# A change to a kernel

A Trainium2 kernel in raw Bass. Each change is traced through the code before it is run; then its result is given, and at the end why.

## The inputs

The reference program's inputs, by name, type and shape:

~~~text
L0_attn_a_hidden_states: float32 [4, 256, 512]
L0_attn_a_w_attn: float32 [512, 1536]
L0_attn_a_b_attn: float32 [1536]
L0_attn_a_w_proj: float32 [512, 512]
L0_attn_a_b_proj: float32 [512]
L0_attn_b_w_gate: float32 [1376, 512]
L0_attn_b_w_up: float32 [1376, 512]
L0_attn_b_w_down: float32 [512, 1376]
L0_ffn_gate_w: float32 [513, 3]
L0_ffn_gate_b: float32 [3]
L0_ffn_w1: float32 [3, 512, 512]
L0_ffn_b1: float32 [3, 512]
L0_ffn_w2: float32 [3, 512, 512]
L0_ffn_b2: float32 [3, 512]
~~~

## The kernel

This version passes the check below. Parts that the changes do not touch are left out, as marked.

~~~python
from contextlib import ExitStack
from typing import NamedTuple
import numpy as np
import concourse.bass as bass
from concourse import mybir
F32 = mybir.dt.float32
F32R = mybir.dt.float32r
BF16 = mybir.dt.bfloat16
U16 = mybir.dt.uint16
I32 = mybir.dt.int32
ALU = mybir.AluOpType
ACT = mybir.ActivationFunctionType
# ... lines 13 to 29 left out
def need(eng, signal, step, k):
    if signal.count(step, k) > 0:
        eng.wait_ge(signal.sem, signal.count(step, k))
# ... lines 33 to 72 left out
class MLPSignals(NamedTuple):
# ... lines 74 to 84 left out
    mask: Signal
# ... lines 86 to 94 left out
def bf16_parts(a, n):
    out = []
    for _ in range(n):
        top = (a.astype(np.float32).view(np.uint32) & 0xFFFF0000).view(np.float32)
        out.append((top.view(np.uint32) >> 16).astype(np.uint16))
        a = a - top.astype(np.float64)
# ... lines 101 to 114 left out
def build(nc, x_in, w_attn, b_attn, w_proj, b_proj, w_gate, w_up, w_down,
          gate_w, gate_b, w1_in, b1_in, w2_in, b2_in, k_alibi, q_alibi, out):
    B, S, D = x_in.shape
# ... lines 118 to 120 left out
    T = B * S // P
    TB = S // P
    E = w1_in.shape[0]
    I = w_gate.shape[1]
# ... lines 125 to 140 left out
    with ExitStack() as ctx:
# ... lines 142 to 147 left out
        def sb(name, shape, dt, offset=None):
# ... lines 149 to 151 left out
            if offset is None:
# ... lines 153 to 214 left out
        W = 4 * KC * D * E
        LATE = 2 * W
        FFN_AT = LATE + W
        FFN_SIZE = 41344
        G_AT = FFN_AT + FFN_SIZE
        H_AT = G_AT + W
# ... lines 221 to 264 left out
        w2_first = split_weight("w2_first", W, LATE)
        w1_second = split_weight("w1_second", G_AT, H_AT)
# ... lines 267 to 328 left out
        ps = ctx.enter_context(nc.psum_tensor("ps", [P, 8, 512], F32))
# ... lines 330 to 376 left out
        group = GroupSignals(scaled=sig("route_scaled", 2), sums=sig("route_sums", 1), taken=sig("route_taken", 1),
# ... lines 378 to 380 left out
        route1 = Route(*rows1, [group, group.later(1)])
        route2 = Route(*rows1.later(T), [group.later(2), group.later(3)])
# ... lines 383 to 389 left out
        mlp = MLPSignals(row=sig("mlp_row", 1), hT_ps=sig("mlp_hT_ps", 1), hT=sig("mlp_hT", 2),
                         hT_low=sig("mlp_hT_low", 1), gate=sig("mlp_gate", 1), up=sig("mlp_up", 2),
                         silu=sig("mlp_silu", 1), size=sig("mlp_size", 1), probe=sig("mlp_probe", 2 + 3 * len(STEPS)),
                         pick=sig("mlp_pick", 7), check=sig("mlp_check", 1), mask=sig("mlp_mask", 2), prod=sig("mlp_prod", 2),
# ... lines 394 to 397 left out
        w1_high, w1_low, w2_high, w2_low = (sig(n, E) for n in ("w1_high", "w1_low", "w2_high", "w2_low"))
# ... lines 399 to 412 left out
        HT_BANK, Y_BANK, AT_BANK = 6, 7, (4, 5)
        FIRST_HT_BANKS = (5, 4)
        FIRST_W2 = (2, 0, 1)
        PROD_BANK = (6, 4, 3)
        CHECK_BANK = 7
        gate_ps = ps[:, 0:3, :].rearrange("p b n -> p (b n)")[:, 0:I]
        up_ps = ps[:, 3:6, :].rearrange("p b n -> p (b n)")[:, 0:I]
        check_ps = ps[0:1, CHECK_BANK, 0:1]
# ... lines 421 to 441 left out
        def _(sp):
# ... lines 443 to 513 left out
            load_experts(w2_in, w2_first[0], w2_here, FIRST_W2)
# ... lines 515 to 523 left out
            load_experts(w1_in, w1_second[0], w1_here, range(E))
# ... lines 525 to 533 left out
        def _(pool):
# ... lines 535 to 591 left out
            def scale_route(norm, route, k):
                first, last = GROUPS[k]
                ts = slice(first * TB, last * TB)
                need(pool, norm.rstd, last * TB - 1, 3)
                need(pool, route.mag, last * TB - 1, 1)
                nc.gpsimd.tensor_tensor(abs_n[:, ts], abs_sum[:, ts], ln_rstd[:, ts],
                                        ALU.mult).then_inc(route.groups[k].scaled.sem, 1)
                need(pool, route.logit, last * TB - 1, E)
                nc.gpsimd.tensor_tensor(logits_n[:, ts, :], logits[:, ts, :],
                                        ln_rstd[:, ts].unsqueeze(2).broadcast_to([P, (last - first) * TB, E]),
                                        ALU.mult).then_inc(route.groups[k].scaled.sem, 1)
            def weight_low(weight, w_high, w_low, use, e):
                need(pool, w_high, use, e + 1)
                raw, low, high = weight
                for c in range(KC):
                    last = nc.gpsimd.tensor_tensor(low[:, e, c], raw[:, e, c], high[:, e, c].bitcast(F32),
                                                   ALU.subtract)
                last.then_inc(w_low.sem, 1)
# ... lines 610 to 621 left out
            scale_route(norm2, route1, 0)
            for t in range((B - 2) * TB, T):
                norm_rstd(norm2, t)
            scale_route(norm2, route1, 1)
# ... lines 626 to 636 left out
            for n in range(T):
# ... lines 638 to 641 left out
                if n == T - 3:
                    scale_route(norm4, route2, 0)
                elif n == T - 2:
                    weight_low(w1_second, w1_high, w1_low, 1, 0)
            norm_rstd(norm4, T - 1)
            scale_route(norm4, route2, 1)
        @block.scalar
        def _(act):
# ... lines 650 to 686 left out
                    nc.scalar.activation(abs_junk[:, :], gate_v[:, 0:D, e], ACT.Copy,
                                         accum_out=gate_sum[:, e:e + 1]).then_inc(gate_ok, 1)
                    act.wait_ge(gate_ok, e + 1)
                nc.scalar.mul(gate_mean[:, :], gate_sum[:, :], -1.0 / D).then_inc(gate_ok, 1)
                act.wait_ge(gate_ok, E + 1)
                for e in range(E):
                    nc.scalar.activation(gate_v[:, 0:D, e], gate_v[:, 0:D, e], ACT.Identity,
                                         bias=gate_mean[:, e:e + 1]).then_inc(gate_ok, 1)
            def second_weights(w2, use, es=range(E)):
                for e in es:
                    weight_high(w2, w2_here, w2_high, use, e)
            def attend(b):
                for g in range(NG):
                    need(act, sT_ps, b, g + 1)
                    if g >= 2:
# ... lines 702 to 711 stand in the diff
                    for n in range(2):
                        normal_row(norm2, n, ffn1.row)
                    for n in range(2):
                        ffn_turned(ffn1, n, FIRST_HT_BANKS[n])
                if b >= 1:
                    magnitudes(norm2, route1, (b - 1) * TB + 1)
            def magnitudes(norm, route, t):
                need(act, norm.stat, t, 2)
                need(act, route.mag, t - 1, 1)
                nc.scalar.activation(abs_junk[:, :], x_sb[:, t, :], ACT.Abs, scale=-1.0, bias=ln_moments[:, t, 0:1],
                                     accum_out=abs_sum[:, t:t + 1]).then_inc(route.mag.sem, 1)
            def normal_row(norm, n, done):
                need(act, norm.rstd, n, 3)
                nc.scalar.activation(h_cur[:, n % 2, :], x_sb[:, n, :], ACT.Identity, scale=ln_rstd[:, n:n + 1],
                                     bias=ln_shift[:, n:n + 1]).then_inc(done.sem, 1)
# ... lines 727 to 787 left out
            for e in range(E):
                weight_high(w1_first, w1_here, w1_high, 0, e)
# ... lines 790 to 792 left out
            def ffn_act(ffn, norm, route, ending):
                for n in range(1, T + 2):
# ... lines 795 to 799 left out
                    if n < T and (n > 1 or ffn is ffn2):
# ... lines 801 to 813 left out
            def to_mlp(n):
# ... lines 815 to 817 left out
                        normal_row(norm3, row, mlp.row)
                    act.wait_ge(wg_here, 32)
                    for c in range(KC):
                        nc.scalar.copy(wg_hi[:, c], wg_raw[:, c]).then_inc(wg_high, 1)
                elif n == T + 1:
                    need(act, ffn1.mix, T - 1, 5)
                    need(act, ffn1.pre, T - 1, 2)
                    for c in range(KC):
                        nc.scalar.copy(wg_end_hi[c][:, :], wg_end_raw[:, c, :]).then_inc(wg_end_high, 1)
                    for row in range(3):
                        mlp_row(row)
            def mlp_row(n):
                need(act, mlp.hT_ps, n, 1)
                high, low, whole = turned(n)
                row_ps = ps[:, row_bank(n), :].rearrange("p (c t) -> p c t", c=KC)
                nc.scalar.copy(high, row_ps).then_inc(mlp.hT.sem, 1)
# ... lines 834 to 839 stand in the diff
            second_weights(w2_first, 0, FIRST_W2[1:])
            ffn_act(ffn1, norm2, route1, to_mlp)
            def sizes(n):
                rows, size = size_rows(n)
                if n == 0:
                    act.wait_ge(first_gate, 1)
                    nc.scalar.activation(rows[:, 0:IM], gate_ps[:, 0:IM], ACT.Silu).then_inc(first_silu, 1)
                need(act, mlp.gate, n, 1)
                need(act, mlp.prod, n - 2, 2)
                part = slice(IM if n == 0 else 0, I)
                nc.scalar.activation(rows[:, part], gate_ps[:, part], ACT.Silu).then_inc(mlp.silu.sem, 1)
                if n == 0:
                    act.wait_ge(first_silu, 1)
                need(act, mlp.silu, n, 1)
                nc.scalar.activation(size[:, :], rows[:, :], ACT.Abs,
# ... lines 855 to 873 left out
            for n in range(T):
# ... lines 875 to 882 left out
                if n >= 2:
                    magnitudes(norm4, route2, n - 2)
            route_exp(route2.groups[0], *GROUPS[0])
            for e in range(E):
                if e == E - 1:
                    need(act, mlp.prod, T - 2, 2)
                weight_high(w1_second, w1_here, w1_high, 1, e)
# ... lines 890 to 897 left out
            second_weights(w2_second, 1, range(E - 1))
            act.wait_ge(wd_read, 1)
            second_weights(w2_second, 1, (E - 1,))
            ffn_act(ffn2, norm4, route2, lambda n: None)
        @block.vector
        def _(dve):
# ... lines 904 to 943 left out
            def residue(b, f):
# ... lines 945 to 949 left out
                for i in range(2):
                    last = nc.vector.scalar_tensor_tensor(
# ... lines 952 to 976 left out
            def attend(b):
                def normalise(g):
                    need(dve, oTr_ps, b, g + 1)
                    o = work[g % 2][:, S:2 * S].rearrange("p (j h e) -> p j h e", j=TB, h=G)
                    nc.vector.reciprocal(rden[:, g % 2, :].rearrange("p (j h) -> p j h", j=TB),
                                         o[:, :, :, HD]).then_inc(rden_ok.sem, 1)
                    need(dve, rden_ok, b, g + 1)
                    scale = rden[:, g % 2, :].rearrange("p (j h) -> p j h", j=TB).unsqueeze(3)
                    nc.vector.tensor_tensor(
                        o_tok[:, :, g * G * HD:(g + 1) * G * HD].rearrange("p j (h d) -> p j h d", h=G),
                        o[:, :, :, 0:HD], scale.broadcast_to([P, TB, G, HD]), ALU.mult).then_inc(norm_ok.sem, 1)
                for g in range(NG):
                    need(dve, pv_ps, b, g + 1)
                    nc.vector.tensor_copy(outT[:, g % 2, :], work[g % 2][:, 0:S]).then_inc(outT_ok.sem, 1)
                    if g >= 1:
                        normalise(g - 1)
                    if b >= 1 and g < 2:
                        norm_stats(norm2, (b - 1) * TB + g)
# ... lines 995 to 1007 stand in the diff
                            i = (2, 4, 6, 7).index(g)
                            logit_row(route1, (b - 1) * TB + i // E, i % E)
                    elif b >= 2 and g >= 2:
                        logit_row(route1, (b - 1) * TB + (g - 2) // E, (g - 2) % E)
                    if b + 2 < B and g == 3:
                        if b == 0:
                            dve.wait_ge(x_rest, 16)
                        ln_moments_of(b + 2)
                    elif b + 2 < B and g == 5:
                        ln_rows(b + 2)
                normalise(NG - 1)
                if b == 1:
                    for e in (1, 2):
                        logit_row(route1, (b - 1) * TB + 1, e)
            def x_plus(b, j):
# ... lines 1023 to 1030 left out
            def logit_row(route, t, e):
                need(dve, route.logit, t, e)
                if t == 0 and e == 0:
                    dve.wait_ge(gate_ok, 2 * E + 1)
                nc.vector.scalar_tensor_tensor(out=junk[:, :], in0=x_sb[:, t, :], scalar=1.0,
                                               in1=gate_v[:, 0:D, e], op0=ALU.mult, op1=ALU.mult,
                                               accum_out=logits[:, t, e:e + 1]).then_inc(route.logit.sem, 1)
            def logit_rows(route, t):
                for e in range(E):
                    logit_row(route, t, e)
# ... lines 1041 to 1080 left out
            def steady(b, g):
                if g == 0:
                    value(b, 0)
                elif g == 1:
# ... lines 1085 to 1087 left out
                elif g == 2:
                    turned_heads_low(b - 1, 1)
                    value(b, 1)
                elif g == 3:
                    for j in range(TB):
                        turned_rows_low(b + 1, j)
                elif g == 5:
                    residue(b + 1, 0)
                elif g == 6:
# ... lines 1097 to 1106 left out
            class Router:
                def __init__(self, route, k, bank, column):
                    self.route, self.group = route, route.groups[k]
                    self.first, self.last = GROUPS[k]
                    self.nb = self.last - self.first
                    self.t0, self.t1 = self.first * TB, self.last * TB
                    self.nt = self.t1 - self.t0
                    self.sums = ps[:, bank, column:column + (2 + E) * self.nb]
                def post(self, ins):
                    links[0] += 1
                    ins.then_inc(route_chain, 1)
                def link(self, ins):
                    self.post(ins)
                    dve.wait_ge(route_chain, links[0])
                def row(self, i, n):
                    return tiny[:, i, 0:n]
                def tiles(self, i):
                    return self.row(i, self.nt * E).rearrange("p (b j e) -> p b j e", b=self.nb, j=TB)
                def take_sums(self):
                    need(dve, self.group.sums, 0, 1)
                    nc.vector.tensor_copy(self.row(1, (2 + E) * self.nb), self.sums).then_inc(self.group.taken.sem, 1)
                def scores(self):
                    nb, nt, row, link, post = self.nb, self.nt, self.row, self.link, self.post
                    tt, ts = nc.vector.tensor_tensor, nc.vector.tensor_scalar
                    need(dve, self.group.taken, 0, 1)
                    vis, text_ = row(1, nb), row(1, 2 * nb)[:, nb:2 * nb]
                    ahead = row(1, (2 + E) * nb)[:, 2 * nb:].rearrange("p (b e) -> p b e", b=nb)
                    link(ts(row(2, nb), vis, 1.0 / (VISION * D), 1e-8, ALU.mult, ALU.add))
                    link(nc.vector.reciprocal(row(3, nb), row(2, nb)))
                    link(nc.vector.scalar_tensor_tensor(out=row(4, nb), in0=text_, scalar=1.0 / ((S - VISION) * D),
                                                        in1=row(3, nb), op0=ALU.mult, op1=ALU.mult))
                    rg = row(5, nb * E).rearrange("p (b e) -> p b e", b=nb)
                    link(tt(rg, row(4, nb).unsqueeze(2).broadcast_to([P, nb, E]),
                            gate_v[:, D:D + 1, :].broadcast_to([P, nb, E]), ALU.mult))
                    link(tt(rg, rg, gate_bias[:, :].unsqueeze(1).broadcast_to([P, nb, E]), ALU.add))
                    self.token = row(6, nb * E).rearrange("p (b e) -> p b e", b=nb)
                    post(tt(self.token, ahead, rg, ALU.add))
                    need(dve, self.group.scaled, 0, 2)
                    link(tt(self.tiles(7), logits_n[:, self.t0:self.t1, :].rearrange("p (b j) e -> p b j e", b=nb),
                            rg.unsqueeze(2).broadcast_to([P, nb, TB, E]), ALU.add))
                    lg = row(7, nt * E).rearrange("p (t e) -> p t e", t=nt)
                    link(nc.vector.tensor_reduce(row(8, nt), lg, AX.X, ALU.max))
                    tt(row(0, nt * E).rearrange("p (t e) -> p t e", t=nt), lg,
                       row(8, nt).unsqueeze(2).broadcast_to([P, nt, E]),
                       ALU.subtract).then_inc(self.group.shifted.sem, 1)
                def ranks(self):
                    nb, row, link, post = self.nb, self.row, self.link, self.post
                    tt, ts = nc.vector.tensor_tensor, nc.vector.tensor_scalar
                    token = self.token
                    first_beats = row(11, 2 * nb).rearrange("p (b e) -> p b e", b=nb)
                    second_beats = row(12, nb)
                    post(tt(first_beats, token[:, :, 0:1].broadcast_to([P, nb, 2]), token[:, :, 1:3], ALU.is_ge))
                    link(tt(second_beats, token[:, :, 1], token[:, :, 2], ALU.is_ge))
                    rank = row(13, nb * E).rearrange("p (b e) -> p b e", b=nb)
                    post(nc.vector.scalar_tensor_tensor(out=rank[:, :, 0], in0=first_beats[:, :, 0], scalar=-1.0,
                                                        in1=first_beats[:, :, 1], op0=ALU.mult, op1=ALU.subtract))
                    post(tt(rank[:, :, 1], first_beats[:, :, 0], second_beats, ALU.subtract))
                    link(tt(rank[:, :, 2], first_beats[:, :, 1], second_beats, ALU.add))
                    self.has = row(14, 3 * nb * E).rearrange("p (s b e) -> p s b e", s=3, b=nb)
                    link(tt(self.has, rank.unsqueeze(1).broadcast_to([P, 3, nb, E]),
                            rank_of[:, :, :].unsqueeze(2).broadcast_to([P, 3, nb, E]), ALU.is_equal))
                    link(nc.vector.tensor_copy(experts[:, 0, self.first:self.last], self.has[:, 2, :, 0]))
# ... lines 1169 to 1177 stand in the diff
                    top = row(15, 2 * nt).rearrange("p (s t) -> p s t", s=2)
                    post(nc.vector.tensor_reduce(total, ex, AX.X, ALU.add))
                    post(nc.vector.tensor_reduce(least, ex, AX.X, ALU.min))
                    link(nc.vector.tensor_reduce(top[:, 0, :], ex, AX.X, ALU.max))
                    link(tt(two, total, least, ALU.subtract))
                    post(tt(top[:, 1, :], two, top[:, 0, :], ALU.subtract))
                    link(nc.vector.scalar_tensor_tensor(out=part, in0=total, scalar=1e-8, in1=two,
# ... lines 1185 to 1190 stand in the diff
                            (post if j < TB - 1 else link)(
                                tt(shares[s][:, :, j, :], top[:, s, j::TB].unsqueeze(2).broadcast_to([P, nb, E]),
                                   self.has[:, s, :, :], ALU.mult))
                def middle_weights(self):
                    nb, t0, t1, link, post = self.nb, self.t0, self.t1, self.link, self.post
                    tt, ts = nc.vector.tensor_tensor, nc.vector.tensor_scalar
                    shares = [coef[:, t0:t1, :].rearrange("p (b j) e -> p b j e", b=nb), self.tiles(16)]
                    link(tt(shares[0], shares[0], shares[1], ALU.add))
                    for s, out_expert in ((0, 0), (1, 2)):
                        post(tt(coef_mid[:, s, t0:t1].rearrange("p (b j) -> p b j", b=nb), shares[0][:, :, :, 1],
                                self.has[:, 2, :, out_expert].unsqueeze(2).broadcast_to([P, nb, TB]), ALU.mult))
                    dve.wait_ge(route_chain, links[0])
                    ts(coef_half[:, t0:t1], coef[:, t0:t1, 2], 0.5, None, ALU.mult).then_inc(self.group.coef.sem, 1)
            def low_part(dst, high, bank, signal):
                nc.vector.tensor_tensor(dst, ps[:, bank, :].rearrange("p (c t) -> p c t", c=KC),
                                        high.bitcast(F32), ALU.subtract).then_inc(signal.sem, 1)
            def weight_low(weight, w_high, w_low, use, e, place):
                need(dve, w_high, use, place + 1)
                raw, low, high = weight
                nc.vector.tensor_tensor(low[:, e], raw[:, e], high[:, e].bitcast(F32),
                                        ALU.subtract).then_inc(w_low.sem, 1)
# ... lines 1212 to 1214 left out
            router = Router(route1, 0, 7, 0)
            def last(g):
                if g == 0:
                    value(B - 1, 0)
                elif g == 1:
                    turned_heads_low(B - 2, 0)
                elif g == 2:
                    turned_heads_low(B - 2, 1)
                    value(B - 1, 1)
                elif g == 6:
                    router.take_sums()
            maxima(B - 1, last)
            for e in range(E):
                weight_low(w1_first, w1_high, w1_low, 0, e, e)
# ... lines 1229 to 1235 left out
            for e in range(2, 2 + E):
                logit_row(route1, (B - 2) * TB + e // E, e % E)
# ... lines 1238 to 1256 left out
            def second_bias(ffn, route, n):
                x = x_sb[:, n, :]
                if n == 0:
                    dve.wait_ge(b2_here, 16 if ffn is ffn1 else 32)
# ... lines 1261 to 1271 left out
            def finish(ffn, route, n, after):
# ... lines 1273 to 1282 left out
                if after is not None:
                    norm_stats(after, n)
            def ffn_dve(ffn, route, after, weights, rest, ending):
                router = Router(route, 1, HT_BANK, 0)
                for n in range(1, T + 2):
# ... lines 1288 to 1291 left out
                    if n < T and (n > 1 or ffn is ffn2):
# ... lines 1293 to 1295 left out
                    if n == 1:
                        weights()
                    if n == 2:
                        rest()
                        logit_rows(route, T - 2)
# ... lines 1301 to 1306 left out
                    if n == 2:
                        logit_rows(route, T - 1)
                    elif n == 3:
                        router.take_sums()
                        router.scores()
                        router.ranks()
                    elif n == 4:
                        router.weights()
                        router.middle_weights()
                    if n < T:
                        mix(ffn, route, n, 0)
            def second_weights(w2, use):
                for e in range(E):
                    weight_low(w2, w2_high, w2_low, use, e, e)
# ... lines 1321 to 1330 left out
            def first_w2_low(place):
                weight_low(w2_first, w2_high, w2_low, 0, FIRST_W2[place], place)
            first_w2_low(0)
            mix(ffn1, route1, 0, 0)
# ... lines 1335 to 1339 left out
            ffn_dve(ffn1, route1, norm3, lambda: first_w2_low(2), lambda: logit_row(route1, (B - 2) * TB + 1, 2),
                    gate_low)
            def search(n):
                k = [0]
                def link(ins):
                    ins.then_inc(mlp.pick.sem, 1)
                    k[0] += 1
                    need(dve, mlp.pick, n, k[0])
                rows, size = size_rows(n)
                need(dve, mlp.probe, n, mlp.probe.per)
                link(nc.vector.tensor_scalar(ladder[:, 0:1], minus_guess[:, n % 2:n % 2 + 1], -1.0, None, ALU.mult))
                link(nc.vector.tensor_scalar(short[:, :], probe_sum[:, n % 2:n % 2 + 1], -0.5, KEEP - I / 2,
                                             ALU.mult, ALU.add))
                need(dve, mlp.prodT_ps, n - 1, 3)
                link(nc.vector.scalar_tensor_tensor(out=mlp_prod[:, :], in0=size[:, :], scalar=ladder[:, 0:1],
                                                    in1=size[:, :], op0=ALU.is_lt, op1=ALU.mult))
                link(nc.vector.max(ladder[:, 1:1 + LADDER], mlp_prod[:, :]))
                link(nc.vector.scalar_tensor_tensor(out=pickout[:, :], in0=numbers[:, :], scalar=short[:, :],
                                                    in1=ladder[:, :], op0=ALU.is_equal, op1=ALU.mult,
                                                    accum_out=threshold[:, :]))
# ... lines 1360 to 1371 stand in the diff
                    search_bits(n)
                with dve.Else():
                    dve.sem_inc(mlp.slow.sem, SLOW)
                need(dve, mlp.slow, n, SLOW)
                nc.vector.tensor_tensor(rows[:, :], rows[:, :], mlp_flag[:, :], ALU.mult).then_inc(mlp.mask.sem, 1)
            def product(n):
                need(dve, mlp.mask, n, 2)
                need(dve, mlp.prodT_ps, n - 1, 3)
                for k, part in enumerate((slice(0, IM), slice(IM, I))):
                    need(dve, mlp.up, n, k + 1)
                    nc.vector.tensor_tensor(mlp_prod[:, part], size_rows(n)[0][:, part], up_ps[:, part], ALU.mult
                                            ).then_inc(mlp.prod.sem, 1)
            def search_bits(n):
                size = size_rows(n)[1]
                need(dve, mlp.pick, n, 7)
# ... lines 1387 to 1404 left out
                def link(ins):
# ... lines 1406 to 1411 left out
                link(nc.vector.tensor_scalar(mlp_flag[:, :], size[:, :], cut, None,
                                             ALU.is_ge, ALU.add, accum_out=cut_count[:, :]))
                link(nc.vector.tensor_scalar(surplus[:, :], cut_count[:, :], -float(KEEP), None, ALU.add))
                link(nc.vector.tensor_scalar(mlp_flag[:, :], size[:, :], cut, None, ALU.is_equal))
                link(nc.vector.tensor_tensor_scan(mlp_prod[:, :], mlp_flag[:, :], mlp_flag[:, :], 0.0,
                                                  ALU.add, ALU.bypass))
                link(nc.vector.scalar_tensor_tensor(out=mlp_flag[:, :], in0=mlp_prod[:, :], scalar=surplus[:, :],
                                                    in1=mlp_flag[:, :], op0=ALU.is_le, op1=ALU.mult))
                link(nc.vector.scalar_tensor_tensor(out=mlp_flag[:, :], in0=size[:, :], scalar=cut,
# ... lines 1421 to 1455 left out
                nc.vector.tensor_tensor(wu_lo[:, c], wu_raw[:, c], wu_hi[:, c].bitcast(F32),
                                        ALU.subtract).then_inc(wu_low, 1)
            nc.vector.tensor_copy(wu_end_hi[:, :, :], wu_end_raw[:, :, :]).then_inc(wu_high, 1)
            dve.wait_ge(wu_high, KC + 1)
            nc.vector.tensor_tensor(wu_end_lo[:, :, :], wu_end_raw[:, :, :], wu_end_hi[:, :, :].bitcast(F32),
                                    ALU.subtract).then_inc(wu_low, 1)
            dve.wait_ge(wd_here, 32)
            nc.vector.tensor_copy(wd_hi[:, :, :], wdT[:, SPLIT, :]).then_inc(wd_high, 1)
            dve.wait_ge(wd_high, 1)
            nc.vector.tensor_tensor(wd_lo[:, :, :], wdT[:, SPLIT, :], wd_hi[:, :, :].bitcast(F32),
                                    ALU.subtract).then_inc(wd_low, 1)
            router = Router(route2, 0, CHECK_BANK, 8)
            search(0)
            for n in range(T):
                if 1 <= n < T - 1:
# ... lines 1471 to 1494 stand in the diff
            ffn_dve(ffn2, route2, None, lambda: None, lambda: None, lambda n: None)
        @block.tensor
        def _(pe):
            def turn_rows(b):
                need(pe, h_ok, b, TB)
                for j in range(TB):
                    if b >= 1:
                        need(pe, v_out, b - 1, j + 1)
                    if b >= 2 and j == 0:
                        need(pe, oT_low, b - 2, TB)
                    for c in range(KC):
                        m = nc.tensor.transpose(row_banks(b)[j][:, c * P:(c + 1) * P],
                                                h_sb[:, j, c * P:(c + 1) * P], ident[:, :])
                    m.then_inc(hT_ps.sem, 1)
            projections = [(hT_ok, wqkv_high, rowsT_hi, wqkv_hi), (hT_ok, wqkv_low, rowsT_hi, wqkv_lo),
                           (hT_low, wqkv_high, rowsT_lo, wqkv_hi)]
            def value(b, j):
                if b >= 1 and j == 0:
                    need(pe, norm_ok, b - 1, NG - 1)
                elif b >= 1:
# ... lines 1515 to 1524 left out
            def turned_part(b, f, between=None):
# ... lines 1526 to 1528 left out
                elif b >= 1:
                    need(pe, hT_low, b, f + 1)
                for m in range(2):
                    if m == 1 and between is not None:
# ... lines 1533 to 1557 left out
            def diagonal(mask, n):
                return mask[:, :].unsqueeze(1).broadcast_to([P, n, P])
            def scores(b, g):
                if g % GHALF == 0:
                    need(pe, scat[g // GHALF], b, scat[g // GHALF].per)
                sl = slot[g % 2]
                if g >= 2:
                    need(pe, max_ok, b, 2 * (g - 1))
                nc.tensor.matmul(sl[:, 0, :].rearrange("p (h k) -> p h k", h=G), ident16[:, :], diagonal(maskS, G),
                                 start=True, stop=False, skip_group_check=True)
                for s in range(2):
                    nc.tensor.matmul(sl[:, 1 + s, :].rearrange("p (h k) -> p h k", h=2)[:, :, P:S], ident16[:, :],
                                     diagonal(maskS, 2), start=True, stop=False, skip_group_check=True)
                for i in range(G):
                    h = g * G + i
                    nc.tensor.matmul(sl[:, 0, i * P:(i + 1) * P], qst[0:SROWS, h, 0:P],
                                     kst[0:SROWS, h, 0:P], start=False, stop=True, skip_group_check=True)
                    m = nc.tensor.matmul(sl[:, 1 + i // 2, (i % 2) * S:(i % 2 + 1) * S],
                                         qst[0:SROWS, h, P:S], kst[0:SROWS, h, :],
                                         start=False, stop=True, skip_group_check=True)
                m.then_inc(s_ps.sem, 1)
# ... lines 1579 to 1584 left out
            def scores_t(b, g):
# ... lines 1586 to 1588 left out
                elif g == 1:
# ... lines 1590 to 1625 left out
            def route_sums(route, k, bank, column):
                first_b, last_b = GROUPS[k]
                nb = last_b - first_b
                need(pe, route.groups[k].scaled, 0, 2)
                first = abs_n[:, first_b * TB:last_b * TB:2]
                second = abs_n[:, first_b * TB + 1:last_b * TB:2]
                part = ps[:, bank, column:column + (2 + E) * nb]
                nc.tensor.matmul(part[:, 0:nb], vision[:, :], first, start=True, stop=True, skip_group_check=True)
                nc.tensor.matmul(part[:, nb:2 * nb], text[:, :], first, start=True, stop=False,
                                 skip_group_check=True)
                nc.tensor.matmul(part[:, nb:2 * nb], ones32[:, :], second, start=False, stop=True,
                                 skip_group_check=True)
                nc.tensor.matmul(part[:, 2 * nb:], first_row[:, :], logits_n[:, first_b * TB:last_b * TB:2, :],
                                 start=True, stop=True, skip_group_check=True
                                 ).then_inc(route.groups[k].sums.sem, 1)
# ... lines 1641 to 1647 left out
            def ffn_front(ffn, route, w1, use, n, ss=range(2)):
                i = n % 2
                b = n // TB
                if n == 0:
                    need(pe, w1_low, use, E)
                    need(pe, route.groups[0].rank, 0, 1)
                elif n == GROUPS[0][1] * TB:
# ... lines 1655 to 1675 left out
            def ffn_back(ffn, w2, use, m):
# ... lines 1677 to 1690 left out
                for k, (s, signal, a, part) in enumerate(products):
                    need(pe, signal, m, s + 1)
                    if m == 0 and part is low:
# ... lines 1694 to 1699 left out
            def ffn_pe(ffn, route, w1, w2, use, bank_free, ending):
                for n in range(1, T + 2):
# ... lines 1702 to 1705 left out
                    if n < T:
                        if n == 4:
                            need(pe, route.groups[1].taken, 0, 1)
                        if n > 1 or ffn is ffn2:
# ... lines 1710 to 1714 left out
                    if n == 3:
                        need(pe, ffn.hT_low, n, 1)
                        route_sums(route, 1, HT_BANK, 0)
                    if n < T:
                        ffn_front(ffn, route, w1, use, n)
            def attend(b):
                need(pe, nm_in, b, nm_in.per)
                need(pe, v_out, b, TB)
                for g in range(NG + 2):
# ... lines 1724 to 1727 left out
                    if 1 <= g <= NG:
# ... lines 1729 to 1731 left out
                        elif b == 0:
# ... lines 1733 to 1736 left out
                    if g == NG + 1 and b < B - 1:
                        scores(b + 1, 0)
# ... lines 1739 to 1754 left out
            for g in range(NG):
                scores(0, g)
# ... lines 1757 to 1761 left out
            for b in range(1, B - 1):
                value(b, 0)
                scores(b, 1)
                pe.wait_ge(norm_ok.sem, norm_ok.count(b - 1, NG))
                turn_heads(b - 1, 0, work[1])
                scores(b, 2)
# ... lines 1768 to 1770 left out
                scores(b, 3)
                turn_rows(b + 1)
                scores(b, 4)
                scores(b, 5)
                turned_part(b + 1, 0)
                scores(b, 6)
                turned_part(b + 1, 1)
                scores(b, 7)
# ... lines 1779 to 1785 left out
            scores(B - 1, 1)
            pe.wait_ge(norm_ok.sem, norm_ok.count(B - 2, NG))
            turn_heads(B - 2, 0, work[1])
            scores(B - 1, 2)
# ... lines 1790 to 1792 left out
            scores(B - 1, 3)
            scores(B - 1, 4)
            pe.wait_ge(v_out.sem, v_out.count(B - 1, TB))
            route_sums(route1, 0, 7, 0)
            for g in (5, 6, 7):
                scores(B - 1, g)
# ... lines 1799 to 1801 left out
            need(pe, route1.groups[0].taken, 0, 1)
# ... lines 1803 to 1807 left out
            ffn_front(ffn1, route1, w1_first, 0, 0, (0,))
            for j in range(TB):
                project_heads(B - 1, j)
            ffn_front(ffn1, route1, w1_first, 0, 0, (1,))
# ... lines 1812 to 1832 left out
                need(pe, mlp.hT, n, 2)
                need(pe, mlp.hT_low, n, 1)
                if n == 1:
                    pe.wait_ge(first_silu, 1)
                else:
                    need(pe, mlp.silu, n - 1, 1)
                for q in qs:
                    if n == 1 and q == QS - 1:
                        need(pe, mlp.silu, 0, 1)
                    if n == 0 and q == QS - 1:
                        pe.wait_ge(wg_end_low, KC)
                    last = wide(0, n, wg_hi, wg_lo, [w[:, :] for w in wg_end_hi], wg_end_lo, q)
                    if n == 0 and q == QS - 2:
                        last.then_inc(first_gate, 1)
                if qs[-1] == QS - 1:
                    last.then_inc(mlp.gate.sem, 1)
# ... lines 1849 to 1856 stand in the diff
                need(pe, mlp.prod, n - 1, 2)
                for q in range(QS):
                    if q == 1 and n >= 1:
                        check(n)
                    if n == 0 and q == QS - 1:
                        pe.wait_ge(wu_low, KC + 1)
                    last = wide(3, n, wu_hi, wu_lo, [wu_end_hi[:, c, :] for c in range(KC)], wu_end_lo, q)
                    if q >= QS - 2:
                        last.then_inc(mlp.up.sem, 1)
            def turn_product(n):
                need(pe, mlp.prod, n, 1)
                need(pe, mlp.hT, min(n + 3, T - 1), 2)
                for k in range(3):
                    if k == 2:
                        need(pe, mlp.prod, n, 2)
                    for c in range(4 * k, min(4 * k + 4, IC)):
# ... lines 1873 to 1876 left out
            def down(n):
# ... lines 1878 to 1890 left out
                for c in [*range(4, SPLIT.start), *range(SPLIT.stop, IC)]:
# ... lines 1892 to 1894 left out
                    elif c == SPLIT.stop:
                        need(pe, mlp.prodT, n, 6)
                    elif c == IC - 1:
                        need(pe, mlp.prodT, n, 7)
                    last = nc.tensor.matmul(ps[:, Y_BANK, :], prodT[0:m, c, :], wdT[0:m, c, :],
                                            start=False, stop=(c == IC - 1))
                last.then_inc(mlp.y_ps.sem, 1)
            ffn_pe(ffn1, route1, w1_first, w2_first, 0, lambda n: need(pe, x_add, B - 1, n),
                   lambda: turn_row(0))
            turn_row(1)
            turn_row(2)
            pe.wait_ge(wg_low, KC)
            gate(0, range(QS))
            gate(1, range(QS))
            need(pe, mlp.hT, 2, 2)
            pe.wait_ge(wu_low, KC)
            for n in range(T):
# ... lines 1912 to 1917 stand in the diff
                    gate(2, (0,))
                    need(pe, ffn1.y_add, T - 1, 1)
                    check(0)
                    gate(2, range(1, QS))
                elif n + 2 < T:
                    gate(n + 2, range(QS))
                if n == T - 3:
                    need(pe, route2.groups[0].taken, 0, 1)
                if n == T - 1:
                    ffn_front(ffn2, route2, w1_second, 1, 0)
                if n == 0:
                    pe.wait_ge(wd_here, 32)
                turn_product(n)
                down(n)
            ffn_pe(ffn2, route2, w1_second, w2_second, 1, lambda n: need(pe, mlp.y_add, T - 1, n - 1), lambda: None)
# ... lines 1933 to 1942 left out
    B, S, D = arrays["in_" + _INS[0]].shape
# ... lines 1944 to 1955 left out
~~~

## The check

Each version is built for the chip and then run in the instruction-level simulator with its race detector on. The run must end, and the outputs must be finite and agree with the reference within bounds. A version can fail by a data race, a semaphore race, a deadlock, NaN or inf, wrong values, a read of memory that it has not written, or a refusal by the build. The simulator fills memory that was never written with NaN and refuses most reads of bytes that still belong to an earlier tile.

## Change 1, to the kernel above

~~~diff
--- before.py
+++ after.py
@@ -702,10 +702,8 @@
                         need(act, pv_ps, b, g - 1)
                     nc.scalar.activation(probsT[:, g % 2, :].rearrange("p (k n) -> p k n", k=3), slot[g % 2],
                                          ACT.Exp).then_inc(exp_ok.sem, 1)
-                    if b == B - 1 and g == 3:
+                    if b == B - 1 and g == 5:
                         route_exp(route1.groups[0], *GROUPS[0])
-                    if b == B - 1 and g == 4:
-                        second_weights(w2_first, 0, FIRST_W2[:1])
                     if b >= 1 and g == 5:
                         magnitudes(norm2, route1, (b - 1) * TB)
                 if b == B - 1:
@@ -834,6 +832,7 @@
                 nc.scalar.copy(whole, row_ps).then_inc(mlp.hT.sem, 1)
                 if n + 2 < T:
                     normal_row(norm3, n + 2, mlp.row)
+            second_weights(w2_first, 0, FIRST_W2[:1])
             functions(ffn1, 0, 0)
             normal_row(norm2, 2, ffn1.row)
             need(act, y_ps, B - 1, TB)
@@ -995,13 +994,14 @@
                     if b == B - 1:
                         if g == 2:
                             router.scores()
-                        elif g == 3:
+                        elif g in (3, 7):
+                            logit_row(route1, (b - 1) * TB, (g - 3) // 4)
+                        elif g == 4:
                             router.ranks()
-                        elif g in (4, 7):
-                            logit_row(route1, (b - 1) * TB, (g - 4) // 3)
                         elif g == 5:
-                            router.weights()
+                            router.tops()
                         elif g == 6:
+                            router.shares()
                             router.middle_weights()
                     elif b == 1:
                         if g in (2, 4, 6, 7):
@@ -1169,9 +1169,11 @@
                     ts(experts[:, 1, self.first:self.last], self.has[:, 2, :, 2], -1.0, 2.0,
                        ALU.mult, ALU.add).then_inc(self.group.rank.sem, 1)
                 def weights(self):
-                    nb, nt, t0, t1, row, link, post = (self.nb, self.nt, self.t0, self.t1, self.row, self.link,
-                                                       self.post)
-                    tt, ts = nc.vector.tensor_tensor, nc.vector.tensor_scalar
+                    self.tops()
+                    self.shares()
+                def tops(self):
+                    nt, row, link, post = self.nt, self.row, self.link, self.post
+                    tt = nc.vector.tensor_tensor
                     need(dve, self.group.exp, 0, 1)
                     ex = row(10, nt * E).rearrange("p (t e) -> p t e", t=nt)
                     total, least, best, two, part, inverse = (row(i, nt) for i in (1, 2, 3, 4, 5, 6))
@@ -1185,6 +1187,10 @@
                                                         op0=ALU.mult, op1=ALU.add))
                     link(nc.vector.reciprocal(inverse, part))
                     link(tt(top, top, inverse.unsqueeze(1).broadcast_to([P, 2, nt]), ALU.mult))
+                def shares(self):
+                    nb, nt, t0, t1, link, post = self.nb, self.nt, self.t0, self.t1, self.link, self.post
+                    tt = nc.vector.tensor_tensor
+                    top = self.row(15, 2 * nt).rearrange("p (s t) -> p s t", s=2)
                     shares = [coef[:, t0:t1, :].rearrange("p (b j) e -> p b j e", b=nb), self.tiles(16)]
                     for s in range(2):
                         for j in range(TB):
@@ -1360,12 +1366,10 @@
                 link(nc.vector.tensor_scalar(mlp_flag[:, :], size[:, :], threshold[:, :], None, ALU.is_ge, ALU.add,
                                              accum_out=cut_count[:, :]))
                 link(nc.vector.tensor_scalar(failed[:, :], cut_count[:, :], float(KEEP), None, ALU.not_equal))
-            def keep_mask(n, then):
+            def keep_mask(n):
                 rows, size = size_rows(n)
                 need(dve, mlp.check, n, 1)
                 nc.vector.tensor_copy(failures[0:1, :], check_ps).then_inc(mlp.mask.sem, 1)
-                if then is not None:
-                    then()
                 need(dve, mlp.mask, n, 1)
                 some = dve.value_load(failures[0:1, 0:1], min_val=0, max_val=P)
                 with dve.If(some > 0):
@@ -1471,24 +1475,25 @@
                     mlp_add(n - 1)
                 if n == T - 1:
                     ffn_low(ffn2, 0, HT_BANK)
-                keep_mask(n, router.take_sums if n == T - 3 else None)
+                keep_mask(n)
                 product(n)
+                if n == T - 3:
+                    router.take_sums()
+                    router.scores()
+                    router.ranks()
+                elif n == T - 1:
+                    logit_rows(route2, T - 3)
                 keep_product(n)
-                if n == T - 2:
-                    for e in range(1, E):
-                        weight_low(w1_second, w1_high, w1_low, 1, e, e)
                 if n + 1 < T:
                     search(n + 1)
-                if n == T - 2:
+                if 1 <= n < T - 2:
+                    logit_rows(route2, n - 1)
+                elif n == T - 2:
+                    weight_low(w1_second, w1_high, w1_low, 1, 1, 1)
                     mlp_add(n)
-                if 1 <= n < T - 1:
-                    logit_rows(route2, n - 1)
-                if n == T - 3:
-                    router.scores()
-                    router.ranks()
-                elif n == T - 2:
-                    router.weights()
-                    router.middle_weights()
+                    weight_low(w1_second, w1_high, w1_low, 1, 2, 2)
+            router.weights()
+            router.middle_weights()
             mix(ffn2, route2, 0, 0)
             second_weights(w2_second, 1)
             mlp_add(T - 1)
@@ -1849,8 +1854,6 @@
             def check(n):
                 need(pe, mlp.pick, n, 7)
                 need(pe, mlp.y_add, n - 1, 1)
-                if n == T - 3:
-                    route_sums(route2, 0, CHECK_BANK, 8)
                 nc.tensor.matmul(check_ps, failed[:, :], ones32[:, 0:1], start=True, stop=True,
                                  skip_group_check=True).then_inc(mlp.check.sem, 1)
             def up(n):
@@ -1912,6 +1915,9 @@
                 if n == T - 1:
                     ffn_turn(ffn2, 0, HT_BANK)
                 up(n)
+                if n == T - 3:
+                    need(pe, mlp.mask, n, 1)
+                    route_sums(route2, 0, CHECK_BANK, 8)
                 if n + 3 < T:
                     turn_row(n + 3)
                 if n == 0:
~~~

### Trace

1. Hunks in order.
 - Scalar `attend`: `route_exp(route1.groups[0], ...)` moves from g 3 to g 5, and the w2 split for `FIRST_W2[:1]` leaves g 4.
 - Scalar, after `mlp_row`: that split now runs before `functions(ffn1, 0, 0)`.
 - Vector `attend`, b = B-1: logits at g 3 and 7, ranks at 4, `tops` at 5, `shares` plus `middle_weights` at 6.
 - `weights` is divided into `tops` and `shares` (tiny rows 1, 2, 4-6, 10, 14-16, and `coef`).
 - `keep_mask` loses its `then`.
 - Vector MLP loop: at n = T-3, `take_sums`, `scores` and `ranks` follow `product`. Row T-3's logits move to n = T-1. `weight_low` of experts 1 and 2 follows `search`. `weights` and `middle_weights` follow the loop.
 - Tensor: `route_sums(route2, 0, CHECK_BANK, 8)` leaves `check` and runs after `up(T-3)`, behind a new wait on `mlp.mask`.

2. Could `route_exp` at g 5 lock Scalar and Vector? Scalar issues the Exp for g 5, then needs `shifted`, which Vector posts in `router.scores()` at g 2. Vector reaches g 2 with `need(dve, pv_ps, b, 3)`, which needs only earlier Exps. At g 5 Vector needs `pv_ps` 6, whose Exp is issued before `route_exp`, and `tops` then runs `need(dve, self.group.exp, 0, 1)`. There is no cycle.

3. Tiny rows in the new order. `scores` leaves `self.token` in row 6, and `ranks` at g 4 reads it. `tops` at g 5 overwrites rows 1, 2 and 4-6. So token is consumed before `inverse` takes row 6. `route_exp` joins row 0, with `shifted` posted by its writer, to row 10, which `tops` reads as `ex`; nothing printed rewrites row 0 between g 2 and g 5.

4. Does the split lose a name? `tops` uses `nt`, `row`, `link`, `post` and `tt`, all bound; `total, least, best, two, part, inverse` are bound too. `shares` binds `nb, nt, t0, t1, link, post, tt` and rebuilds `top = self.row(15, 2 * nt)`, the same bytes. The local list `shares` shadows nothing, since the method is called as `self.shares()`. The last write of `top` is a `link`, so it is complete before `shares` reads it. `ts` is used in neither.

5. Logit indices. `(g - 3) // 4` gives 0 at g 3 and 1 at g 7: row (B-2)*TB, experts 0 and 1. After the attention, `range(2, 2 + E)` continues with expert 2 of that row. `need(dve, route.logit, t, e)` sees increments in the same sequence as before. Row (B-2)*TB of `x_sb` is already used by `norm_stats` at g 0, so g 3 is not too early.

6. The moved w2 split. Does something earlier wait for its `w2_high`? The first printed consumer is `first_w2_low(0)`, after Vector's attention work. Scalar reaches the split ahead of `functions(ffn1, 0, 0)` and ahead of `FIRST_W2[1:]`, so the order 2, 0, 1 is kept. The body of `weight_high` is left out, but running later cannot precede its own load wait. Nothing printed makes it depend on `functions`.

7. Bank 7 in the MLP: the check sum is at `ps[0:1, 7, 0:1]`, the route sums start at column 8, and `Y_BANK` is also 7. The Trainium skill's PSUM page makes a same-bank, same-quadrant overlap of two engines an error even at other columns. Does `route_sums` collide with Vector's copy of `check_ps`? The copy is `nc.vector.tensor_copy(failures[0:1, :], check_ps).then_inc(mlp.mask.sem, 1)`, and Tensor now waits `need(pe, mlp.mask, n, 1)` first. `mlp.mask` has 2 increments per n: count(T-3, 1) is met by the copy, as the second of T-4 comes before it and the second of T-3 is behind Vector's own wait on the first. Neither a collision nor an ambiguous count follows.

8. `first_mm` in `route_sums` clears bits over the bank; the check value has been read and y(T-4) was added before `check` (`need(pe, mlp.y_add, n - 1, 1)`). Within the sums the start flags and columns are unchanged: the first-second pair for `text` stays consecutive, and the last matmul only follows it.

9. Can y overwrite the sums before Vector reads? Between `route_sums` and `down(T-3)`: `turn_row` is skipped, since n + 3 = T, and `gate(T-1)` writes banks 0-2. Then `need(pe, route2.groups[0].taken, 0, 1)` stands before `turn_product` and `down`. `take_sums` posts `taken` on the copy itself, so bank 7 is free.

10. Deadlock at T-3. Tensor: up(T-3) with check, mask, `scaled`, sums. Vector: keep_mask, then `product`, which needs `mlp.up` counts 1 and 2, both posted before the mask wait; then `take_sums`. `scaled` comes from GpSimd at its n = T-3 and needs `mag` and `logit` up to the end of group 0. Scalar's part of that pass is partly left out (875 to 882). However, the old code waited for `scaled` inside `check(T-3)`, before up, the mask and the product of T-3 existed. That path therefore needed none of them, and the new wait comes strictly later with more work done. Group 0's logits end before row T-4 (`GROUPS[0]` precedes the two last batches), and row T-5's logits still run at n = T-4.

11. Logits of route2: `1 <= n < T - 2` yields rows 0 to T-4. Then n = T-1 yields row T-3, and `ffn_dve` yields T-2 and T-1. No row is dropped and the sequence is ascending. The second group's scaling on GpSimd is issued after its loop, so it simply waits. `x_sb[:, T-3]` was finalised by `mlp_add(T-3)` at n = T-2; its ffn2 addition comes later.

12. Weight lows. At n = T-2 Vector runs search(T-1), `weight_low` 1, mlp_add(T-2), `weight_low` 2. They need `w1_high` 2 and 3 from Scalar, after its whole loop and `route_exp`. Previously Vector waited for those before search(T-1), so Scalar does not depend on that search; expert E-1 needs `mlp.prod` of T-2, already posted. mlp_add(T-2) needs down(T-2), whose inputs precede it. Tensor's `need(pe, w1_low, use, E)` at n = T-1 gets three increments before Vector's n = T-1. Writing the lows later can only ease the reuse of their region.

13. `weights` after the loop: `exp` of route2 group 0 is produced by Scalar after its loop, without needing coefficients. Does anything in Vector's n = T-1 need `group.coef`? keep_mask needs check(T-1), and product needs up(T-1). Tensor's `ffn_front(ffn2, ..., 0)` needs `w1_low` and `rank`, and rank was posted at T-3. No printed line needs coef there.

14. `mix(ffn2, route2, 0, 0)` now directly follows `middle_weights`. Could it read `coef_half`, whose last write has no self-wait? The Trainium skill's VectorE page says the drain does not make same-engine read-after-write safe. `middle_weights` waits `route_chain` for `coef` and `coef_mid`; only `coef_half` relies on `group.coef`. The body of `mix` is left out, so its wait cannot be read, and this stays a residual risk.

15. Weighing: the riskiest new access is the route sums written into bank 7 beside the check value and y. It is closed by `need(pe, mlp.mask, n, 1)` before it and by `need(pe, route2.groups[0].taken, 0, 1)` after it. The remaining doubt is the unseen wait in `mix`. No failure follows from the printed lines, so a pass is forecast.

Verdict before the run: it passes the check (chance of passing: 80 in 100).

### Result

The version passed the check. It also gave the right result on a Trainium2 chip.

## Why change 1 passed

A near version failed with a data race:

~~~text
PsumBankConflict: PSUM bank conflict (core 0): PE WRITE(ps) and the earlier DVE READ(ps) both use PSUM bank 7, partitions 0-31, and nothing orders them: the earlier instruction is DVE instruction #647 and engine PE is only synchronized with DVE instructions through #646.
Prior Instruction I-3254 : DVE TensorCopy wait:S[mlp_check]>=6 out=[dt.int32@failures_98_set:[[1, 1], [1, 1]]] in=[dt.float32@ps_set+3584:[[4096, 1], [1, 1]]]  update:S[mlp_mask]++1
[cut]
~~~

From that version to this one:

~~~diff
--- before.py
+++ after.py
@@ -1917,4 +1917,5 @@
                 up(n)
                 if n == T - 3:
+                    need(pe, mlp.mask, n, 1)
                     route_sums(route2, 0, CHECK_BANK, 8)
                 if n + 3 < T:
~~~

The easiest place to break was the moved `route_sums(route2, 0, CHECK_BANK, 8)`. `check_ps` is column 0 of bank 7 in partition 0, and the sums start at column 8 of the same bank, so PE's new write shares a bank and quadrant with Vector's copy into `failures`.

The near version lacked `need(pe, mlp.mask, n, 1)`. Its message names PE WRITE(ps) against that `TensorCopy`: source offset 3584 = 7 × 512, PE synchronized only through DVE #646, the copy being #647. It waits for `mlp_check` 6, that is n = 5, the n = T-3 pass if T is 8. The PE waits printed in `up` cover only earlier reads; none covers this one. The added wait is met by the increment on the copy itself: count 11 at n = 5, since `mlp.mask` has 2 per n.

Before the change, `route_sums` preceded the check matmul on PE, and the copy waits for that matmul; `take_sums` followed, and `down` came after `taken`. Disjoint columns do not help: the Trainium skill's PSUM page makes any two engines on one bank and quadrant a collision, and the message applies that rule. After the sums, `need(pe, route2.groups[0].taken, 0, 1)` still holds back `down(T-3)`.

The trace in hindsight. The forecast was right. Step 7 decided it: it found the bank 7 overlap and closed it with the mask wait, exactly the line whose absence failed in the near version; step 9 closed the other side with `taken`. Step 10 is false in one detail: it puts the old wait "before up" of T-3, but `check(n)` runs at `q == 1`, so slice 0 of that `up` was already issued. The no-cycle conclusion stands. Steps 6, 10 and 14 touched left-out bodies (`weight_high`, lines 875 to 882, `mix`). The passes in the simulator and on the chip give no sign of the `coef_half` fault that step 14 left open, though the wait inside `mix` is still unprinted.

To carry over. When a PSUM write moves past another engine's read of the same bank and quadrant, even at other columns, check that the writer waits on an increment that covers that read, such as one posted by that read itself.
